# A change to a kernel

A Trainium2 kernel in raw Bass. Each change is traced through the code before it is run; then its result is given, and at the end why.

## The inputs

From the reference program:

~~~python
kernel_name = 'mk_rec_standalone_d1_rec_r8_f56a24'
_drawn_inputs = setup_inputs
def setup_inputs(seed: int=0):
    np.random.seed(seed)
    _w = jnp.asarray
    def _rec_inputs():
        import jax
        import jax.numpy as jnp
        _rk = jax.random.key(seed)
        r_users = jax.random.randint(jax.random.fold_in(_rk, 1), (1024,), 19, 49991, jnp.int32)
        return r_users
    r_users = _rec_inputs()
    def _L0_rec_setup():
        import jax, jax.numpy as jnp
        import numpy as np
        NUM_USERS = 6250
        NUM_ITEMS = 12500
        N_NODES = NUM_USERS + NUM_ITEMS
        NNZ = 250000
        LATENT = 64
        MINI = 16
        N_LAYERS = 3
        BATCH = 1024
        def _propagate(all_emb, rows, cols, vals):
            acc = all_emb
            x = all_emb
            for _ in range(N_LAYERS):
                x = jax.ops.segment_sum(vals[:, None] * x[cols], rows, num_segments=N_NODES)
                acc = acc + x
            return acc / (N_LAYERS + 1)
        def _upsample_nearest(x):
            idx = jnp.arange(LATENT) * MINI // LATENT
            return x[:, idx]
        key = jax.random.key(seed)
        ks = jax.random.split(key, 10)
        return {'emb_user': 0.1 * jax.random.normal(ks[0], (NUM_USERS, LATENT), jnp.float32), 'emb_item': 0.1 * jax.random.normal(ks[1], (NUM_ITEMS, LATENT), jnp.float32), 'bias_user': jnp.zeros((NUM_USERS, 1), jnp.float32), 'bias_item': jnp.zeros((NUM_ITEMS, 1), jnp.float32), 'mm_emb_user': 0.1 * jax.random.normal(ks[2], (NUM_USERS, MINI), jnp.float32), 'mm_emb_item': 0.1 * jax.random.normal(ks[3], (NUM_ITEMS, MINI), jnp.float32), 'graph_vals': jax.random.uniform(ks[4], (NNZ,), jnp.float32) / 32.0, 'users': jax.random.randint(ks[5], (BATCH,), 0, NUM_USERS, jnp.int32), 'graph_rows': jax.random.randint(ks[6], (NNZ,), 0, N_NODES, jnp.int32), 'graph_cols': jax.random.randint(ks[7], (NNZ,), 0, N_NODES, jnp.int32)}
    _L0_rec_all = _L0_rec_setup()
    _L0_rec_in = {k: v for k, v in _L0_rec_all.items() if k in ('emb_user', 'emb_item', 'bias_user', 'bias_item', 'mm_emb_user', 'mm_emb_item', 'graph_vals', 'graph_rows', 'graph_cols')}
    del _L0_rec_all
    return {'r_users': r_users, 'L0_rec_emb_user': _L0_rec_in['emb_user'], 'L0_rec_emb_item': _L0_rec_in['emb_item'], 'L0_rec_bias_user': _L0_rec_in['bias_user'], 'L0_rec_bias_item': _L0_rec_in['bias_item'], 'L0_rec_mm_emb_user': _L0_rec_in['mm_emb_user'], 'L0_rec_mm_emb_item': _L0_rec_in['mm_emb_item'], 'L0_rec_graph_vals': _L0_rec_in['graph_vals'], 'L0_rec_graph_rows': _L0_rec_in['graph_rows'], 'L0_rec_graph_cols': _L0_rec_in['graph_cols']}
def setup_inputs(seed=0):
    import zlib
    import numpy as np
    out = dict(_drawn_inputs(seed))
    spreads = {'L0_rec_bias_user': (0.0, 0.44), 'L0_rec_bias_item': (0.0, 0.1)}
    factors = {'L0_rec_emb_user': 8.0,
     'L0_rec_emb_item': 8.0,
     'L0_rec_mm_emb_user': 8.0,
     'L0_rec_mm_emb_item': 8.0,
     'L0_rec_graph_vals': 8.0}
    for name, (base, spread) in spreads.items():
        noise = np.random.default_rng([zlib.crc32(name.encode()), seed]).standard_normal(out[name].shape)
        drawn = base * np.exp(spread * noise) if base else spread * noise
        out[name] = jnp.asarray(drawn.astype(out[name].dtype))
    for name, factor in factors.items():
        out[name] = (out[name] * factor).astype(out[name].dtype)
    return out
~~~

## The kernel

This version passes the check below.

~~~python
from contextlib import ExitStack
import concourse.bass as bass
from concourse import mybir
FP32 = mybir.dt.float32
BF16 = mybir.dt.bfloat16
I32 = mybir.dt.int32
ALU = mybir.AluOpType
ACT = mybir.ActivationFunctionType
AX = mybir.AxisListType
P = 128
USERS, ITEMS, F, MINI = 6250, 12500, 64, 16
NODES = USERS + ITEMS
NNZ = 250000
BATCH = 1024
LAYERS = 3
TILES = -(-NODES // P)
TABLE = TILES * P
ZERO_ROW = TABLE - 1
TW = TILES + TILES % 2
SG = 14
SORT_ITERS = -(-NNZ // (P * 2 * SG))
T = SORT_ITERS * 2 * SG
EDGES = T * P
LAST_E = NNZ - (P - 1) * T
LOW = 16
HIGH = -(-TILES // LOW)
PACK = P // LOW
HG = 7 * PACK
HSLOTS = 5
HIST_ITERS = T // (HG * HSLOTS)
assert HIST_ITERS * HG * HSLOTS == T
UNITS = 2
UNIT = P // UNITS
LG = 8
RING = 2 * LG
K_LEAST = -(-(EDGES + (TILES - 1) * (UNIT - 1)) // P)
LAYER_ITERS = -(-K_LEAST // RING)
K = LAYER_ITERS * RING
UCOLS = -(-K * UNITS // P)
R_SLOTS = 8
AHEAD = 4
PS_SLOTS = 4
UTILES = -(-USERS // P)
U_LANES = USERS - (UTILES - 1) * P
I_FIRST = UTILES * P - USERS
I_TILES = (NODES // P) - UTILES
I_LAST = NODES - (NODES // P) * P
NB = 500
MT = BATCH // P
def build(nc, users, emb_u, emb_i, bias_u, bias_i, mm_u, mm_i, vals, rows, cols, out):
    table = nc.dram_tensor("table", [TABLE, F], FP32)
    slots = nc.dram_tensor("slots", [P * K, 4], I32)
    bias_parts = nc.dram_tensor("bias_parts", [3, ITEMS], BF16)
    unit_map = nc.dram_tensor("unit_map", [P, UCOLS], I32)
    user_rows = nc.dram_tensor("user_rows", [P * UTILES, F], FP32)
    table_v = table.rearrange("(p t) f -> p (t f)", p=P)
    slots_v = slots.rearrange("(p k) w -> p (k w)", p=P)
    out_v = out.rearrange("(p m) n -> p m n", m=MT)
    with ExitStack() as ctx:
        def sb(name, shape, dt):
            return ctx.enter_context(nc.sbuf_tensor(name, shape, dt))
        def sem(name):
            return ctx.enter_context(nc.semaphore(name))
        arena = sb("arena", [P, ITEMS], FP32)
        payload = arena[:, 0:4 * T].rearrange("p (t w) -> p t w", w=4)
        payload_i = payload.bitcast(I32)
        rows_i = arena[:, 4 * T:5 * T].bitcast(I32)
        cols_i = arena[:, 5 * T:6 * T].bitcast(I32)
        resident = arena[:, 0:4 * (K + RING)].bitcast(I32).rearrange("p (k w) -> p k w", w=4)
        below = arena[:, 4 * (K + RING):ITEMS].bitcast(BF16)[:, 0:UCOLS * TILES].rearrange(
            "p (j t) -> p j t", t=TILES)
        parts = arena[:, :].bitcast(BF16)
        items_12 = parts[:, 0:ITEMS]
        items_33 = parts[:, ITEMS:2 * ITEMS]
        rated = sb("rated", [P, MT, NB], FP32)
        flat = rated[:, :, :].rearrange("p m n -> p (m n)")
        vals_f = flat[:, 0:T]
        bits = flat[:, T:2 * T].bitcast(I32)
        new = sb("new", [P, TILES * F], FP32)
        total = sb("total", [P, TILES * F], FP32)
        new3 = new[:, :].rearrange("p (t f) -> p t f", f=F)
        items_3b = new[:, :].bitcast(BF16)[:, 0:ITEMS]
        flat_b = rated[:, :, :].rearrange("p m n -> p (m n)").bitcast(BF16)
        rest1 = flat[:, 0:1024].rearrange("p (n c) -> p n c", n=2)
        part2 = flat_b[:, 3072:4096].rearrange("p (n c) -> p n c", n=2)
        urest = flat[:, 2048:2048 + MT * P]
        hot_hl = total[:, 0:HSLOTS * HG * LOW].bitcast(BF16).rearrange(
            "p (s a c v) -> p s a c v", s=HSLOTS, a=2, c=HG)
        high_i = total[:, HSLOTS * HG * LOW:HSLOTS * HG * LOW + T].bitcast(I32)
        low_i = total[:, HSLOTS * HG * LOW + T:HSLOTS * HG * LOW + 2 * T].bitcast(I32)
        mini = sb("mini", [P, TILES, MINI], FP32)
        fill_sb = sb("fill_sb", [P, K // RING, 4], I32)
        unit_off = sb("unit_off", [1, P * UCOLS], I32)
        gathered = sb("gathered", [P, RING, F], FP32)
        spread = sb("spread", [P, R_SLOTS, P], FP32)
        ring = sb("ring", [P, 2, LG, 4], I32)
        ring_f = ring[:, :, :, :].bitcast(FP32)
        pay = sb("pay", [P, 2, SG, 4], I32)
        pay_f = pay[:, :, :, :].bitcast(FP32)
        onehot = sb("onehot", [P, 2 * SG, TW], BF16)
        picked = sb("picked", [P, SG, TW], BF16)
        rank = sb("rank", [P, 2, SG], FP32)
        rank_i = sb("rank_i", [P, SG], I32)
        rank_lo = sb("rank_lo", [P, SG], I32)
        rank_hi = sb("rank_hi", [P, SG], I32)
        place = sb("place", [P, 2, SG], I32)
        iota_i = sb("iota_i", [P, TW], I32)
        lane_i = sb("lane_i", [P, 1], I32)
        lane_f = sb("lane_f", [P, 1], FP32)
        iota_t = sb("iota_t", [P, TW], BF16)
        iota_l = sb("iota_l", [P, P], FP32)
        ident = sb("ident", [P, P], FP32)
        ones = sb("ones", [P, P], BF16)
        earlier = sb("earlier", [P, P], BF16)
        not_earlier = sb("not_earlier", [P, P], BF16)
        zeros = sb("zeros", [P, TW], FP32)
        zeros_b = sb("zeros_b", [P, TW], BF16)
        ones_row = sb("ones_row", [1, P], FP32)
        filled = sb("filled", [P, TW], I32)
        units = sb("units", [P, TW], FP32)
        upto = sb("upto", [P, TW], FP32)
        base = sb("base", [P, 2, TW], FP32)
        unit_no = sb("unit_no", [P, UCOLS], I32)
        unit_tile = sb("unit_tile", [P, UCOLS], FP32)
        unit_word = sb("unit_word", [P, UCOLS], I32)
        who = sb("who", [P, MT], I32)
        who_f = sb("who_f", [P, 4, MT], FP32)
        who_i = sb("who_i", [P, 4, MT], I32)
        who_bias = sb("who_bias", [P, MT], FP32)
        who_emb = sb("who_emb", [P, MT, F], FP32)
        staging = onehot[:, :, :].rearrange("p c t -> p (c t)").bitcast(FP32)
        istage = staging[:, 0:1024].rearrange("p (n q o f) -> p n q o f", n=2, q=4, o=2)
        ustage = staging[:, 1024:2048].rearrange("p (m o f) -> p m o f", m=MT, o=2)
        spread_b = spread[:, :, :].rearrange("p r l -> p (r l)").bitcast(BF16)
        gathered_b = gathered[:, :, :].rearrange("p r f -> p (r f)").bitcast(BF16)
        u1 = spread_b[:, 0:MT * P]
        u2 = spread_b[:, MT * P:2 * MT * P]
        u3 = gathered_b[:, 0:MT * P]
        u12 = gathered_b[:, MT * P:2 * MT * P]
        u3b = sb("u3b", [P, MT * P], BF16)
        bias_f = sb("bias_f", [125, ITEMS // 125], FP32)
        bias_r = sb("bias_r", [125, ITEMS // 125], FP32)
        bias_p = sb("bias_p", [125, 3, ITEMS // 125], BF16)
        same_high = sb("same_high", [P, PACK, LOW], FP32)
        own_high = sb("own_high", [P, HIGH, LOW], FP32)
        group_i = sb("group_i", [P, 2], I32)
        group_f = sb("group_f", [P, 2], FP32)
        block_i = sb("block_i", [P, PACK, LOW], I32)
        blocks = sb("blocks", [P, PACK, LOW], FP32)
        diagonal = sb("diagonal", [P, LOW], FP32)
        by_tile = sb("by_tile", [P, HIGH, LOW], FP32)
        high_no = sb("high_no", [P, HIGH, LOW], I32)
        ones_f = sb("ones_f", [P, P], FP32)
        psum = ctx.enter_context(nc.psum_tensor("psum", [P, 8, 512], FP32))
        pairs = psum[:, 2, 0:P]
        counts = psum[:, 0, 0:HIGH * LOW]
        running = psum[:, 1, 0:2 * TW]
        s_const = sem("s_const")
        s_blank = sem("s_blank")
        s_rows = sem("s_rows")
        s_cols = sem("s_cols")
        s_vals = sem("s_vals")
        s_emb = sem("s_emb")
        s_mini = sem("s_mini")
        s_x0 = sem("s_x0")
        s_dve = sem("s_dve")
        s_ready = sem("s_ready")
        s_fill = sem("s_fill")
        s_filled = sem("s_filled")
        s_hot = sem("s_hot")
        s_tiled = sem("s_tiled")
        s_counts = sem("s_counts")
        s_hotused = sem("s_hotused")
        s_base = sem("s_base")
        s_oh = sem("s_oh")
        s_ranked = sem("s_ranked")
        s_read = sem("s_read")
        s_copy = sem("s_copy")
        s_conv = sem("s_conv")
        s_place = sem("s_place")
        s_scat = [sem(f"s_scat{h}") for h in range(2)]
        s_pace = sem("s_pace")
        s_dvepace = sem("s_dvepace")
        s_uword = sem("s_uword")
        s_umap = sem("s_umap")
        s_uoff = sem("s_uoff")
        s_table = sem("s_table")
        s_tot = sem("s_tot")
        s_clean = sem("s_clean")
        s_head = sem("s_head")
        s_rest = sem("s_rest")
        s_pay = sem("s_pay")
        s_g = [sem(f"s_g{c}") for c in range(RING)]
        s_spread = sem("s_spread")
        s_chunk = sem("s_chunk")
        s_add = sem("s_add")
        s_who = sem("s_who")
        s_whoidx = sem("s_whoidx")
        s_whobias = sem("s_whobias")
        s_urows = sem("s_urows")
        s_uemb = sem("s_uemb")
        s_ut = sem("s_ut")
        s_stage = sem("s_stage")
        s_it = sem("s_it")
        s_bias = sem("s_bias")
        s_biasp = sem("s_biasp")
        s_biasd = sem("s_biasd")
        s_biast = sem("s_biast")
        s_part1 = sem("s_part1")
        s_rest1 = sem("s_rest1")
        s_part2 = sem("s_part2")
        s_part3 = sem("s_part3")
        s_placed = sem("s_placed")
        s_ustage = sem("s_ustage")
        s_u = sem("s_u")
        s_rate = sem("s_rate")
        s_sig = sem("s_sig")
        s_out = [sem(f"s_out{m}") for m in range(MT)]
        batches = [[(0, UTILES + 4 * n, 4)] for n in range(I_TILES // 4)] + [[(0, UTILES - 1, 1), (1, TILES - 2, 2)]]
        columns = [[(0, I_FIRST + 4 * P * n, 4 * P)] for n in range(I_TILES // 4)] + \
            [[(U_LANES, 0, I_FIRST), (P, ITEMS - I_LAST - P, P + I_LAST)]]
        def width(n):
            return sum(k for _, _, k in batches[n]) * P
        block = ctx.enter_context(nc.Block())
        @block.sync
        def _(sp):
            sp.wait_ge(s_blank, 1)
            sp.dma_start(rows_i[0:P - 1, :], rows[0:(P - 1) * T].rearrange("(p t) -> p t", t=T)).then_inc(s_rows, 16)
            sp.dma_start(rows_i[P - 1:P, 0:LAST_E], rows[(P - 1) * T:NNZ].rearrange("(p t) -> p t", p=1)).then_inc(s_rows, 16)
            sp.wait_ge(s_blank, 2)
            sp.dma_start(cols_i[0:P - 1, :], cols[0:(P - 1) * T].rearrange("(p t) -> p t", t=T)).then_inc(s_cols, 16)
            sp.dma_start(cols_i[P - 1:P, 0:LAST_E], cols[(P - 1) * T:NNZ].rearrange("(p t) -> p t", p=1)).then_inc(s_cols, 16)
            sp.wait_ge(s_fill, 2)
            for n in range(RING):
                w = 4 * (K // RING)
                sp.dma_start(slots_v[:, n * w:(n + 1) * w], fill_sb[:, :, :].rearrange("p k w -> p (k w)")).then_inc(s_filled, 16)
            sp.wait_ge(s_blank, 4)
            for dst, ue, ie, s in ((new3, emb_u, emb_i, s_emb), (mini[:, :, :], mm_u, mm_i, s_mini)):
                sp.dma_start(dst[:, 0:UTILES - 1, :], ue[0:(UTILES - 1) * P, :].rearrange("(t p) f -> p t f", p=P)).then_inc(s, 16)
                sp.dma_start(dst[0:U_LANES, UTILES - 1, :], ue[(UTILES - 1) * P:USERS, :]).then_inc(s, 16)
                sp.dma_start(dst[U_LANES:P, UTILES - 1, :], ie[0:I_FIRST, :]).then_inc(s, 16)
                sp.dma_start(dst[:, UTILES:UTILES + I_TILES, :], ie[I_FIRST:I_FIRST + I_TILES * P, :].rearrange("(t p) f -> p t f", p=P)).then_inc(s, 16)
                sp.dma_start(dst[0:I_LAST, TILES - 1, :], ie[I_FIRST + I_TILES * P:ITEMS, :]).then_inc(s, 16)
            sp.wait_ge(s_x0, 1)
            sp.dma_start(table_v, new[:, :]).then_inc(s_table, 16)
            sp.wait_ge(s_uword, 1)
            sp.dma_start(unit_map[:, :], unit_word[:, :]).then_inc(s_umap, 16)
            sp.wait_ge(s_umap, 16)
            sp.dma_start(unit_off[0:1, :], unit_map.rearrange("(o p) j -> o (p j)", o=1)).then_inc(s_uoff, 16)
            sp.wait_ge(s_biasp, 1)
            for k in range(3):
                sp.dma_start(bias_parts[k:k + 1, :].rearrange("o (p n) -> (o p) n", p=125), bias_p[:, k, :]).then_inc(s_biasd, 16)
            for h in range(2):
                sp.wait_ge(s_scat[h], 16 * SG * SORT_ITERS)
            res = arena[:, 0:4 * (K + RING)].bitcast(I32)
            sp.dma_start(res[:, 0:4 * RING], slots_v[:, 0:4 * RING]).then_inc(s_head, 16)
            sp.dma_start(res[:, 4 * RING:4 * K], slots_v[:, 4 * RING:4 * K]).then_inc(s_rest, 16)
            sp.dma_start(res[:, 4 * K:4 * (K + RING)], slots_v[:, 0:4 * RING]).then_inc(s_rest, 16)
            with sp.Fori(1, LAYERS) as layer:
                sp.wait_ge(s_add, layer * (K * UNITS) + UNITS * PS_SLOTS)
                sp.dma_start(table_v, new[:, :]).then_inc(s_table, 16)
            sp.wait_ge(s_tot, LAYERS + 1)
            sp.dma_start(user_rows.rearrange("(p t) f -> p (t f)", p=P), total[:, 0:UTILES * F]).then_inc(s_urows, 16)
            sp.wait_ge(s_biasd, 48)
            sp.dma_start(items_3b[F:F + 3, :], bias_parts[:, :]).then_inc(s_biast, 16)
            with sp.Fori(0, ITEMS // NB) as j:
                for m in range(MT):
                    sp.wait_ge(s_sig, j * MT + (MT + m + 1))
                    sp.dma_start(out_v[:, m, bass.ds(j * NB, NB)], rated[:, m, :]).then_inc(s_out[m], 16)
            for m in range(MT):
                sp.wait_ge(s_out[m], 16 * (ITEMS // NB))
        @block.scalar
        def _(act):
            act.wait_ge(s_blank, 3)
            act.dma_start(vals_f[0:P - 1, :], vals[0:(P - 1) * T].rearrange("(p t) -> p t", t=T)).then_inc(s_vals, 16)
            act.dma_start(vals_f[P - 1:P, 0:LAST_E], vals[(P - 1) * T:NNZ].rearrange("(p t) -> p t", p=1)).then_inc(s_vals, 16)
            act.dma_start(bias_f[:, :], bias_i.rearrange("(p n) -> p n", p=125)).then_inc(s_bias, 16)
            act.dma_start(who[:, :], users.rearrange("(p m) -> p m", m=MT)).then_inc(s_who, 16)
            act.wait_ge(s_tot, LAYERS + 1)
            def stage(n):
                if n >= 2:
                    act.wait_ge(s_it, n - 1)
                for q, t, k in batches[n]:
                    last = nc.scalar.activation(
                        istage[:, n % 2, q:q + k, :, :],
                        total[:, t * F:(t + k) * F].rearrange("p (t o f) -> p t o f", t=k, o=1).broadcast_to([P, k, 2, F]),
                        ACT.Copy, scale=1.0 / (LAYERS + 1))
                last.then_inc(s_stage, 1)
            stage(0)
            for n in range(len(batches)):
                if n + 1 < len(batches):
                    stage(n + 1)
                act.wait_ge(s_it, n + 1)
                for c, a, w in columns[n]:
                    last = nc.scalar.activation(items_12[:, a:a + w], psum[:, n % 2, c:c + w], ACT.Copy)
                last.then_inc(s_part1, 1)
                act.wait_ge(s_rest1, n + 1)
                w = width(n)
                if n >= 2:
                    act.wait_ge(s_placed, n - 1)
                nc.scalar.activation(part2[:, n % 2, 0:w], rest1[:, n % 2, 0:w], ACT.Copy).then_inc(s_part2, 1)
            act.wait_ge(s_uemb, 16 * MT)
            nc.scalar.activation(ustage, who_emb[:, :, :].rearrange("p m (o f) -> p m o f", o=1).broadcast_to([P, MT, 2, F]),
                                 ACT.Copy, scale=1.0 / (LAYERS + 1)).then_inc(s_ustage, 1)
            act.wait_ge(s_whobias, 16 * MT)
            act.sem_inc(s_sig, MT)
            def rate(j, first):
                for m in range(MT):
                    act.wait_ge(s_rate, j * MT + (m + 1))
                    if not first:
                        act.wait_ge(s_out[m], j * 16)
                    nc.scalar.activation(rated[:, m, :], psum[:, m, 0:NB], ACT.Sigmoid,
                                         bias=who_bias[:, m:m + 1]).then_inc(s_sig, 1)
            rate(0, True)
            with act.Fori(1, ITEMS // NB) as j:
                rate(j, False)
        @block.gpsimd
        def _(pool):
            pool.iota(iota_i[:, :], pattern=[[1, TW]], base=0, channel_multiplier=0).then_inc(s_const, 1)
            pool.iota(lane_i[:, :], pattern=[[1, 1]], base=0, channel_multiplier=1).then_inc(s_const, 1)
            pool.iota(block_i[:, :, :], pattern=[[1, PACK], [0, LOW]], base=0, channel_multiplier=0).then_inc(s_const, 1)
            pool.iota(high_no[:, :, :], pattern=[[1, HIGH], [0, LOW]], base=0, channel_multiplier=0).then_inc(s_const, 1)
            pool.iota(unit_no[:, :], pattern=[[1, UCOLS]], base=0, channel_multiplier=UCOLS).then_inc(s_const, 1)
            pool.memset(fill_sb[:, :, 1:4], 0).then_inc(s_fill, 1)
            pool.memset(fill_sb[:, :, 0:1], ZERO_ROW).then_inc(s_fill, 1)
            pool.wait_ge(s_emb, 16 * 5)
            pool.wait_ge(s_mini, 16 * 5)
            new4 = new[:, :].rearrange("p (t r) -> p t r", r=F // MINI)
            small = mini[:, :, :].rearrange("p t (f o) -> p (t f) o", o=1).broadcast_to([P, TILES * MINI, F // MINI])
            pool.tensor_tensor(new4, new4, small, ALU.add).then_inc(s_x0, 1)
            pool.wait_ge(s_filled, 16 * RING)
            with pool.Fori(0, SORT_ITERS) as i:
                for h in range(2):
                    pool.wait_ge(s_place, i * 2 + (h + 1))
                    pool.sem_inc(s_pace, 1)
                    for c in range(SG):
                        pool.indirect_dma_start(
                            out=slots[:, :], out_offset=bass.IndirectOffsetOnAxis(ap=place[:, h, c:c + 1], axis=0),
                            in_=pay[:, h, c, :], in_offset=None).then_inc(s_scat[h], 16)
            with pool.Fori(0, LAYERS) as layer:
                pool.wait_ge(s_table, layer * 16 + 16)
                pool.sem_inc(s_pace, 1)
                with pool.Fori(0, LAYER_ITERS) as i:
                    for h in range(2):
                        pool.wait_ge(s_pay, (layer * LAYER_ITERS + i) * 2 + (h + 1))
                        pool.sem_inc(s_pace, 1)
                        for c in range(LG):
                            pool.indirect_dma_start(
                                out=gathered[:, h * LG + c, :], out_offset=None, in_=table[:, :],
                                in_offset=bass.IndirectOffsetOnAxis(ap=ring[:, h, c, 0:1], axis=0)).then_inc(s_g[h * LG + c], 16)
            pool.wait_ge(s_whoidx, 1)
            for m in range(MT):
                pool.indirect_dma_start(
                    out=who_bias[:, m:m + 1], out_offset=None, in_=bias_u[:, :],
                    in_offset=bass.IndirectOffsetOnAxis(ap=who_i[:, 0, m:m + 1], axis=0)).then_inc(s_whobias, 16)
            pool.wait_ge(s_urows, 16)
            for m in range(MT):
                pool.indirect_dma_start(
                    out=who_emb[:, m, :], out_offset=None, in_=user_rows[:, :],
                    in_offset=bass.IndirectOffsetOnAxis(ap=who_i[:, 3, m:m + 1], axis=0)).then_inc(s_uemb, 16)
        @block.vector
        def _(dve):
            chain = [0]
            def link(ins):
                chain[0] += 1
                ins.then_inc(s_dve, 1)
                dve.wait_ge(s_dve, chain[0])
            nc.vector.memset(rows_i[96:P, LAST_E:T], ZERO_ROW).then_inc(s_blank, 1)
            nc.vector.memset(cols_i[96:P, LAST_E:T], ZERO_ROW).then_inc(s_blank, 1)
            nc.vector.memset(vals_f[96:P, LAST_E:T], 0.0).then_inc(s_blank, 1)
            nc.vector.memset(new3[:, TILES - 1, :], 0.0)
            nc.vector.memset(mini[:, TILES - 1, :], 0.0)
            link(nc.vector.memset(ones_row[:, :], 1.0))
            dve.sem_inc(s_blank, 1)
            nc.vector.memset(ones[:, :], 1.0)
            nc.vector.memset(zeros[:, :], 0.0)
            nc.vector.memset(zeros_b[:, :], 0.0)
            nc.vector.memset(u3b[F:F + 3, :], 1.0)
            dve.wait_ge(s_const, 5)
            nc.vector.tensor_copy(lane_f[:, :], lane_i[:, :])
            nc.vector.tensor_copy(iota_t[:, :], iota_i[:, :])
            link(nc.vector.tensor_copy(iota_l[:, :], iota_i[:, 0:P]))
            nc.vector.tensor_scalar(ident[:, :], iota_l[:, :], lane_f[:, 0:1], None, ALU.is_equal)
            nc.vector.tensor_scalar(earlier[:, :], iota_l[:, :], lane_f[:, 0:1], None, ALU.is_gt)
            nc.vector.tensor_scalar(not_earlier[:, :], iota_l[:, :], lane_f[:, 0:1], None, ALU.is_le).then_inc(s_ready, 1)
            nc.vector.tensor_scalar(group_i[:, 0:1], lane_i[:, :], LOW.bit_length() - 1, None, ALU.logical_shift_right)
            nc.vector.tensor_scalar(group_i[:, 1:2], lane_i[:, :], LOW - 1, None, ALU.bitwise_and)
            link(nc.vector.memset(ones_f[:, :], 1.0))
            link(nc.vector.tensor_copy(group_f[:, :], group_i[:, :]))
            nc.vector.tensor_scalar(same_high[:, :, :], block_i[:, :, :], group_f[:, 0:1], None, ALU.is_equal)
            nc.vector.tensor_scalar(own_high[:, :, :], high_no[:, :, :], group_f[:, 1:2], None, ALU.is_equal)
            dve.wait_ge(s_rows, 32)
            nc.vector.tensor_scalar(high_i, rows_i, 7 + LOW.bit_length() - 1, None, ALU.logical_shift_right)
            link(nc.vector.tensor_scalar(low_i, rows_i, 7, LOW - 1, ALU.logical_shift_right, ALU.bitwise_and))
            def hot_group(i, q, first):
                if not first:
                    dve.wait_ge(s_hotused, i * HSLOTS + (q + 1 - HSLOTS))
                for a, of in enumerate((high_i, low_i)):
                    of = of[:, bass.ds(i * (HG * HSLOTS) + q * HG, HG)].rearrange("p (c o) -> p c o", o=1)
                    last = nc.vector.tensor_tensor(
                        hot_hl[:, q, a, :, :], of.broadcast_to([P, HG, LOW]),
                        iota_l[:, 0:LOW].rearrange("p (o v) -> p o v", o=1).broadcast_to([P, HG, LOW]), ALU.is_equal)
                last.then_inc(s_hot, 1)
            for q in range(HSLOTS):
                hot_group(0, q, True)
            with dve.Fori(1, HIST_ITERS) as i:
                for q in range(HSLOTS):
                    hot_group(i, q, False)
            dve.wait_ge(s_vals, 32)
            nc.vector.tensor_copy(payload[:, :, 1], vals_f)
            link(nc.vector.tensor_scalar(bits, rows_i, 7, None, ALU.logical_shift_right))
            link(nc.vector.tensor_copy(payload[:, :, 3], bits))
            link(nc.vector.tensor_scalar(bits, rows_i, P - 1, None, ALU.bitwise_and))
            link(nc.vector.tensor_copy(payload[:, :, 2], bits))
            dve.wait_ge(s_cols, 32)
            nc.vector.tensor_scalar(bits, cols_i, 7, None, ALU.logical_shift_right)
            link(nc.vector.tensor_scalar(rows_i, cols_i, P - 1, None, ALU.bitwise_and))
            link(nc.vector.scalar_tensor_tensor(payload_i[:, :, 0], rows_i, float(TILES), bits, ALU.mult, ALU.add))
            dve.wait_ge(s_hotused, HIST_ITERS * HSLOTS)
            link(nc.vector.tensor_tensor(blocks[:, :, :], pairs.rearrange("p (c v) -> p c v", c=PACK), same_high[:, :, :], ALU.mult))
            link(nc.vector.tensor_reduce(diagonal[:, :], blocks[:, :, :].rearrange("p c v -> p v c"), AX.X, ALU.add))
            nc.vector.tensor_tensor(by_tile[:, :, :], own_high[:, :, :],
                                    diagonal[:, :].rearrange("p (o v) -> p o v", o=1).broadcast_to([P, HIGH, LOW]),
                                    ALU.mult).then_inc(s_tiled, 1)
            dve.wait_ge(s_counts, 1)
            link(nc.vector.tensor_scalar(filled[:, :], counts[:, 0:TW], float(UNIT - 1), None, ALU.add))
            link(nc.vector.tensor_scalar(filled[:, :], filled[:, :], UNIT.bit_length() - 1, None, ALU.logical_shift_right))
            link(nc.vector.tensor_copy(units[:, :], filled[:, :]))
            link(nc.vector.tensor_tensor_scan(upto[:, :], units[:, :], zeros[:, :], 0.0, ALU.add, ALU.add))
            link(nc.vector.tensor_tensor(base[:, 0, :], upto[:, :], units[:, :], ALU.subtract))
            nc.vector.tensor_scalar(base[:, 1, :], base[:, 0, :], float(UNIT), None, ALU.mult)
            nc.vector.tensor_scalar(base[:, 0, :], base[:, 0, :], float(UNIT), None, ALU.mult).then_inc(s_base, 1)
            def hot(h, c):
                nc.vector.tensor_scalar(onehot[:, c, :], iota_t[:, :], pay_f[:, h, c, 3:4], None,
                                        ALU.is_equal)
                nc.vector.tensor_scalar(onehot[:, c + 1, :], iota_t[:, :], pay_f[:, h, c + 1, 3:4], None,
                                        ALU.is_equal).then_inc(s_oh, 1)
            def rank_group(i, h, first):
                if not first:
                    dve.wait_ge(s_scat[h], i * (16 * SG))
                nc.vector.tensor_copy(pay[:, h, :, :], payload_i[:, bass.ds(i * (2 * SG) + h * SG, SG), :]).then_inc(s_copy, 1)
                dve.wait_ge(s_copy, i * 2 + (h + 1))
                hot(h, 0)
                for c in range(0, SG, 2):
                    if c + 2 < SG:
                        hot(h, c + 2)
                    dve.wait_ge(s_ranked, i * SG + (h * SG + c) // 2 + 1)
                    for e in range(2):
                        last = nc.vector.tensor_tensor_reduce(
                            out=picked[:, c + e, :], in0=running[:, e * TW:(e + 1) * TW], in1=onehot[:, c + e, :], scale=1.0,
                            scalar=0.0, op0=ALU.mult, op1=ALU.add, accum_out=rank[:, h, c + e:c + e + 1])
                    last.then_inc(s_read, 1)
                dve.wait_ge(s_read, i * SG + (h + 1) * SG // 2)
                nc.vector.tensor_copy(rank_i[:, :], rank[:, h, :]).then_inc(s_conv, 1)
                dve.wait_ge(s_conv, (i * 2 + h) * 2 + 1)
                nc.vector.tensor_scalar(rank_lo[:, :], rank_i[:, :], P - 1, None, ALU.bitwise_and)
                nc.vector.tensor_scalar(rank_hi[:, :], rank_i[:, :], 7, None, ALU.logical_shift_right).then_inc(s_conv, 1)
                dve.wait_ge(s_conv, (i * 2 + h) * 2 + 2)
                nc.vector.scalar_tensor_tensor(place[:, h, :], rank_lo[:, :], float(K), rank_hi[:, :],
                                               ALU.mult, ALU.add).then_inc(s_place, 1)
            for h in range(2):
                rank_group(0, h, True)
            with dve.Fori(1, SORT_ITERS) as i:
                for h in range(2):
                    rank_group(i, h, False)
            n_b = unit_no[:, :].rearrange("p (j o) -> p j o", o=1).broadcast_to([P, UCOLS, TILES])
            u_b = upto[:, 0:TILES].rearrange("p (o t) -> p o t", o=1).broadcast_to([P, UCOLS, TILES])
            link(nc.vector.tensor_tensor(below, u_b, n_b, ALU.is_le))
            link(nc.vector.tensor_reduce(unit_tile[:, :], below, AX.X, ALU.add))
            nc.vector.tensor_scalar(unit_word[:, :], unit_tile[:, :], float(TILES - 1), float(F),
                                    ALU.min, ALU.mult).then_inc(s_uword, 1)
            dve.wait_ge(s_who, 16)
            link(nc.vector.tensor_copy(who_f[:, 0, :], who[:, :]))
            link(nc.vector.tensor_scalar(who_f[:, 1, :], who_f[:, 0, :], 0.0, float(USERS), ALU.is_lt, ALU.mult))
            link(nc.vector.tensor_tensor(who_f[:, 2, :], who_f[:, 0, :], who_f[:, 1, :], ALU.add))
            link(nc.vector.tensor_scalar(who_i[:, 0, :], who_f[:, 2, :], 0.0, float(USERS - 1), ALU.max, ALU.min))
            nc.vector.tensor_scalar(who_i[:, 1, :], who_i[:, 0, :], P - 1, None, ALU.bitwise_and)
            link(nc.vector.tensor_scalar(who_i[:, 2, :], who_i[:, 0, :], 7, None, ALU.logical_shift_right))
            nc.vector.scalar_tensor_tensor(who_i[:, 3, :], who_i[:, 1, :], float(UTILES), who_i[:, 2, :],
                                           ALU.mult, ALU.add).then_inc(s_whoidx, 1)
            dve.wait_ge(s_bias, 16)
            link(nc.vector.tensor_copy(bias_p[:, 0, :], bias_f[:, :]))
            link(nc.vector.tensor_tensor(bias_r[:, :], bias_f[:, :], bias_p[:, 0, :], ALU.subtract))
            link(nc.vector.tensor_copy(bias_p[:, 1, :], bias_r[:, :]))
            nc.vector.tensor_tensor(bias_p[:, 2, :], bias_r[:, :], bias_p[:, 1, :], ALU.subtract).then_inc(s_biasp, 1)
            dve.wait_ge(s_x0, 1)
            nc.vector.tensor_copy(total[:, :], new[:, :]).then_inc(s_tot, 1)
            dve.sem_inc(s_add, UNITS * PS_SLOTS)
            dve.wait_ge(s_head, 16)
            for h in range(2):
                nc.vector.tensor_copy(ring[:, h, :, :], resident[:, h * LG:(h + 1) * LG, :]).then_inc(s_pay, 1)
            def values(n):
                h, c = n // LG % 2, n % LG
                nc.vector.tensor_scalar(spread[:, n % R_SLOTS, :], iota_l[:, :], ring_f[:, h, c, 2:3],
                                        ring_f[:, h, c, 1:2], ALU.is_equal, ALU.mult).then_inc(s_spread, 1)
            dve.wait_ge(s_pay, 1)
            for n in range(AHEAD):
                values(n)
            dve.wait_ge(s_rest, 32)
            dve.wait_ge(s_uoff, 16)
            with dve.Fori(0, LAYERS) as layer:
                dve.wait_ge(s_table, layer * 16 + 16)
                dve.wait_ge(s_tot, layer + 1)
                nc.vector.memset(new[:, :], 0.0).then_inc(s_clean, 1)
                dve.wait_ge(s_clean, layer + 1)
                dve.sem_inc(s_dvepace, 1)
                with dve.Fori(0, LAYER_ITERS) as i:
                    done = (layer * LAYER_ITERS + i) * RING
                    for h in range(2):
                        dve.wait_ge(s_pay, (layer * LAYER_ITERS + i) * 2 + (h + 2))
                        _, at = nc.values_load_multi_w_load_instructions(
                            unit_off[0:1, bass.ds(i * (RING * UNITS) + h * LG * UNITS, LG * UNITS)],
                            engines=(mybir.EngineType.DVE,), min_val=0, max_val=(TILES - 1) * F,
                            skip_runtime_bounds_check_because="the chip clamps each to (TILES - 1) * F above")
                        for c in range(0, LG, 2):
                            n = h * LG + c
                            dve.wait_ge(s_chunk, done + (n + 2))
                            for k in range(2 * UNITS):
                                dve.wait_ge(s_add, done * UNITS + (UNITS * (PS_SLOTS + n) + k))
                                tile = new[:, bass.ds(at[c * UNITS + k], F)]
                                nc.vector.tensor_tensor(tile, tile, psum[:, (n % PS_SLOTS) * UNITS + k, 0:F],
                                                        ALU.add).then_inc(s_add, 1)
                                if k < 2:
                                    values(n + AHEAD + k)
                        nc.vector.tensor_copy(ring[:, h, :, :], resident[:, bass.ds(i * RING + (RING + h * LG), LG), :]).then_inc(s_pay, 1)
                dve.wait_ge(s_add, (layer + 1) * (K * UNITS) + UNITS * PS_SLOTS)
                nc.vector.tensor_tensor(total[:, :], total[:, :], new[:, :], ALU.add).then_inc(s_tot, 1)
            dve.wait_ge(s_tot, LAYERS + 1)
            for n in range(len(batches)):
                dve.wait_ge(s_part1, n + 1)
                for c, a, w in columns[n]:
                    last = nc.vector.tensor_tensor(rest1[:, n % 2, c:c + w], psum[:, n % 2, c:c + w],
                                                   items_12[:, a:a + w], ALU.subtract)
                last.then_inc(s_rest1, 1)
                dve.wait_ge(s_part2, n + 1)
                for c, a, w in columns[n]:
                    nc.vector.tensor_copy(items_12[F:P, a:a + w], part2[F:P, n % 2, c:c + w])
                    last = nc.vector.tensor_tensor(items_33[:, a:a + w], rest1[:, n % 2, c:c + w],
                                                   part2[:, n % 2, c:c + w], ALU.subtract)
                last.then_inc(s_part3, 1)
                dve.wait_ge(s_part3, n + 1)
                for c, a, w in columns[n]:
                    last = nc.vector.tensor_copy(items_3b[0:F, a:a + w], items_33[0:F, a:a + w])
                last.then_inc(s_placed, 1)
            dve.wait_ge(s_ut, 1)
            users_p = psum[:, 2:4, :].rearrange("p a c -> p (a c)")
            link(nc.vector.tensor_copy(u1, users_p))
            link(nc.vector.tensor_tensor(urest, users_p, u1, ALU.subtract))
            link(nc.vector.tensor_copy(u2, urest))
            nc.vector.tensor_copy(u12[0:F, :], u1[0:F, :])
            nc.vector.tensor_copy(u12[F:P, :], u2[F:P, :])
            link(nc.vector.tensor_tensor(u3, urest, u2, ALU.subtract))
            nc.vector.tensor_copy(u3b[0:F, :], u3[0:F, :]).then_inc(s_u, 1)
        @block.tensor
        def _(pe):
            pe.wait_ge(s_ready, 1)
            pe.matmul(pairs, ones[:, :], zeros_b[:, 0:P], start=True, stop=True, skip_group_check=True)
            with pe.Fori(0, HIST_ITERS) as i:
                for q in range(HSLOTS):
                    pe.wait_ge(s_hot, i * HSLOTS + (q + 1))
                    for c in range(0, HG, PACK):
                        high, low = (hot_hl[:, q, a, c:c + PACK, :].rearrange("p c v -> p (c v)") for a in range(2))
                        last = pe.matmul(pairs, high, low, start=False, stop=True, skip_group_check=True)
                    last.then_inc(s_hotused, 1)
            pe.wait_ge(s_tiled, 1)
            pe.matmul(counts, ones_f[:, :], by_tile[:, :, :].rearrange("p h l -> p (h l)"), start=True, stop=True).then_inc(s_counts, 1)
            pe.wait_ge(s_base, 1)
            pe.matmul(running, ones_row[:, :], base[0:1, :, :].rearrange("p a t -> p (a t)"), start=True, stop=True, skip_group_check=True)
            with pe.Fori(0, SORT_ITERS) as i:
                for h in range(2):
                    for c in range(0, SG, 2):
                        n = (h * SG + c) // 2 + 1
                        pair = onehot[:, c:c + 2, :].rearrange("p a t -> p (a t)")
                        pe.wait_ge(s_oh, i * SG + n)
                        pe.matmul(running, earlier[:, :], pair, start=False, stop=True, skip_group_check=True)
                        pe.matmul(running[:, TW:2 * TW], ones[:, :], onehot[:, c, :], start=False, stop=True, skip_group_check=True).then_inc(s_ranked, 1)
                        pe.wait_ge(s_read, i * SG + n)
                        pe.matmul(running, not_earlier[:, :], pair, start=False, stop=True, skip_group_check=True)
                        pe.matmul(running[:, 0:TW], ones[:, :], onehot[:, c + 1, :], start=False, stop=True, skip_group_check=True)
            with pe.Fori(0, LAYERS) as layer:
                with pe.Fori(0, LAYER_ITERS) as i:
                    done = (layer * LAYER_ITERS + i) * RING
                    for n in range(RING):
                        pe.wait_ge(s_spread, done + (n + 1))
                        pe.wait_ge(s_g[n], (layer * LAYER_ITERS + i) * 16 + 16)
                        pe.wait_ge(s_add, done * UNITS + UNITS * (n + 1))
                        for u in range(UNITS):
                            a, b = u * UNIT, (u + 1) * UNIT
                            last = pe.matmul(psum[:, (n % PS_SLOTS) * UNITS + u, 0:F], spread[a:b, n % R_SLOTS, :],
                                             gathered[a:b, n, :], start=True, stop=True)
                        last.then_inc(s_chunk, 1)
            pe.wait_ge(s_tot, LAYERS + 1)
            for n in range(len(batches)):
                pe.wait_ge(s_stage, n + 1)
                if n >= 2:
                    pe.wait_ge(s_rest1, n - 1)
                for q in range(width(n) // P):
                    last = pe.transpose(psum[:, n % 2, q * P:(q + 1) * P],
                                        istage[:, n % 2, q, :, :].rearrange("p o f -> p (o f)"), ident[:, :])
                last.then_inc(s_it, 1)
            pe.wait_ge(s_ustage, 1)
            for m in range(MT):
                last = pe.transpose(psum[:, 2 + m // 4, m % 4 * P:(m % 4 + 1) * P],
                                    ustage[:, m, :, :].rearrange("p o f -> p (o f)"), ident[:, :])
            last.then_inc(s_ut, 1)
            pe.wait_ge(s_placed, len(batches))
            pe.wait_ge(s_u, 1)
            pe.wait_ge(s_biast, 16)
            with pe.Fori(0, ITEMS // NB) as j:
                cols_j = bass.ds(j * NB, NB)
                for m in range(MT):
                    pe.wait_ge(s_sig, j * MT + (m + 1))
                    of, rows_m = psum[:, m, 0:NB], slice(m * P, (m + 1) * P)
                    pe.matmul(of, u1[:, rows_m], items_12[:, cols_j], start=True, stop=False)
                    pe.matmul(of, u2[:, rows_m], items_12[:, cols_j], start=False, stop=False)
                    pe.matmul(of, u3[:, rows_m], items_12[:, cols_j], start=False, stop=False)
                    pe.matmul(of, u12[:, rows_m], items_33[:, cols_j], start=False, stop=False)
                    pe.matmul(of, u3b[0:F + 3, rows_m], items_3b[0:F + 3, cols_j], start=False, stop=True).then_inc(s_rate, 1)
_INS = ["r_users", "L0_rec_emb_user", "L0_rec_emb_item", "L0_rec_bias_user", "L0_rec_bias_item",
        "L0_rec_mm_emb_user", "L0_rec_mm_emb_item", "L0_rec_graph_vals", "L0_rec_graph_rows",
        "L0_rec_graph_cols"]
def kernel(**inputs):
    import numpy as _np
    import concourse.bacc as _bacc
    from concourse import mybir as _mybir
    from concourse.bass_utils import run_bass_kernel_spmd as _run
    nc = _bacc.Bacc("TRN2", target_bir_lowering=False, num_devices=1)
    arrays, args = {}, []
    for name in _INS:
        a = _np.ascontiguousarray(inputs[name])
        if name == "L0_rec_bias_item":
            a = a.reshape(-1)
        arrays[name] = a
        args.append(nc.dram_tensor(name, a.shape, _mybir.dt.from_np(a.dtype), kind="ExternalInput").ap())
    args.append(nc.dram_tensor("out", (BATCH, ITEMS), _mybir.dt.float32, kind="ExternalOutput").ap())
    build(nc, *args)
    r = _run(nc, [arrays], core_ids=[0])
    return r.results[0]["out"]
~~~

## The check

Each version is built for the chip and then run in the instruction-level simulator with its race detector on. The run must end, and the outputs must be finite and agree with the reference within bounds. A version can fail by a data race, a semaphore race, a deadlock, NaN or inf, wrong values, a read of memory that it has not written, or a refusal by the build. The simulator fills memory that was never written with NaN and refuses most reads of bytes that still belong to an earlier tile.

## Change 1, to the kernel above

~~~diff
--- before.py
+++ after.py
@@ -20,6 +20,9 @@
 SG = 14
 SORT_ITERS = -(-NNZ // (P * 2 * SG))
 T = SORT_ITERS * 2 * SG
+X0_TILES = 3
+X0_ITERS = TILES // X0_TILES
+assert X0_ITERS * X0_TILES == TILES and X0_ITERS + 1 < SORT_ITERS
 EDGES = T * P
 LAST_E = NNZ - (P - 1) * T
 LOW = 16
@@ -85,9 +88,11 @@
         part2 = flat_b[:, 3072:4096].rearrange("p (n c) -> p n c", n=2)
         urest = flat[:, 2048:2048 + MT * P]
         hot_hl = total[:, 0:HSLOTS * HG * LOW].bitcast(BF16).rearrange(
-            "p (s a c v) -> p s a c v", s=HSLOTS, a=2, c=HG)
+            "p (s a g v c) -> p s a g v c", s=HSLOTS, a=2, v=LOW, c=PACK)
         high_i = total[:, HSLOTS * HG * LOW:HSLOTS * HG * LOW + T].bitcast(I32)
         low_i = total[:, HSLOTS * HG * LOW + T:HSLOTS * HG * LOW + 2 * T].bitcast(I32)
+        high_b = rated[:, :, :].rearrange("p m n -> p (m n)").bitcast(BF16)[:, 2 * T:3 * T]
+        low_b = rated[:, :, :].rearrange("p m n -> p (m n)").bitcast(BF16)[:, 3 * T:4 * T]
         mini = sb("mini", [P, TILES, MINI], FP32)
         fill_sb = sb("fill_sb", [P, K // RING, 4], I32)
         unit_off = sb("unit_off", [1, P * UCOLS], I32)
@@ -141,15 +146,16 @@
         bias_f = sb("bias_f", [125, ITEMS // 125], FP32)
         bias_r = sb("bias_r", [125, ITEMS // 125], FP32)
         bias_p = sb("bias_p", [125, 3, ITEMS // 125], BF16)
-        same_high = sb("same_high", [P, PACK, LOW], FP32)
+        same_chunk = sb("same_chunk", [P, LOW, PACK], FP32)
         own_high = sb("own_high", [P, HIGH, LOW], FP32)
         group_i = sb("group_i", [P, 2], I32)
         group_f = sb("group_f", [P, 2], FP32)
-        block_i = sb("block_i", [P, PACK, LOW], I32)
-        blocks = sb("blocks", [P, PACK, LOW], FP32)
+        block_i = sb("block_i", [P, LOW, PACK], I32)
+        blocks = sb("blocks", [P, LOW, PACK], FP32)
         diagonal = sb("diagonal", [P, LOW], FP32)
         by_tile = sb("by_tile", [P, HIGH, LOW], FP32)
         high_no = sb("high_no", [P, HIGH, LOW], I32)
+        value_no = sb("value_no", [P, HG // PACK, LOW, PACK], BF16)
         ones_f = sb("ones_f", [P, P], FP32)
         psum = ctx.enter_context(nc.psum_tensor("psum", [P, 8, 512], FP32))
         pairs = psum[:, 2, 0:P]
@@ -241,7 +247,7 @@
                 sp.dma_start(dst[U_LANES:P, UTILES - 1, :], ie[0:I_FIRST, :]).then_inc(s, 16)
                 sp.dma_start(dst[:, UTILES:UTILES + I_TILES, :], ie[I_FIRST:I_FIRST + I_TILES * P, :].rearrange("(t p) f -> p t f", p=P)).then_inc(s, 16)
                 sp.dma_start(dst[0:I_LAST, TILES - 1, :], ie[I_FIRST + I_TILES * P:ITEMS, :]).then_inc(s, 16)
-            sp.wait_ge(s_x0, 1)
+            sp.wait_ge(s_x0, X0_ITERS)
             sp.dma_start(table_v, new[:, :]).then_inc(s_table, 16)
             sp.wait_ge(s_uword, 1)
             sp.dma_start(unit_map[:, :], unit_word[:, :]).then_inc(s_umap, 16)
@@ -318,16 +324,13 @@
         def _(pool):
             pool.iota(iota_i[:, :], pattern=[[1, TW]], base=0, channel_multiplier=0).then_inc(s_const, 1)
             pool.iota(lane_i[:, :], pattern=[[1, 1]], base=0, channel_multiplier=1).then_inc(s_const, 1)
-            pool.iota(block_i[:, :, :], pattern=[[1, PACK], [0, LOW]], base=0, channel_multiplier=0).then_inc(s_const, 1)
+            pool.iota(block_i[:, :, :], pattern=[[0, LOW], [1, PACK]], base=0, channel_multiplier=0).then_inc(s_const, 1)
             pool.iota(high_no[:, :, :], pattern=[[1, HIGH], [0, LOW]], base=0, channel_multiplier=0).then_inc(s_const, 1)
             pool.iota(unit_no[:, :], pattern=[[1, UCOLS]], base=0, channel_multiplier=UCOLS).then_inc(s_const, 1)
+            for q in range(HSLOTS):
+                pool.memset(hot_hl[:, q, 0, :, HIGH:LOW, :], 0.0).then_inc(s_const, 1)
             pool.memset(fill_sb[:, :, 1:4], 0).then_inc(s_fill, 1)
             pool.memset(fill_sb[:, :, 0:1], ZERO_ROW).then_inc(s_fill, 1)
-            pool.wait_ge(s_emb, 16 * 5)
-            pool.wait_ge(s_mini, 16 * 5)
-            new4 = new[:, :].rearrange("p (t r) -> p t r", r=F // MINI)
-            small = mini[:, :, :].rearrange("p t (f o) -> p (t f) o", o=1).broadcast_to([P, TILES * MINI, F // MINI])
-            pool.tensor_tensor(new4, new4, small, ALU.add).then_inc(s_x0, 1)
             pool.wait_ge(s_filled, 16 * RING)
             with pool.Fori(0, SORT_ITERS) as i:
                 for h in range(2):
@@ -376,30 +379,33 @@
             nc.vector.memset(zeros[:, :], 0.0)
             nc.vector.memset(zeros_b[:, :], 0.0)
             nc.vector.memset(u3b[F:F + 3, :], 1.0)
-            dve.wait_ge(s_const, 5)
+            dve.wait_ge(s_const, 5 + HSLOTS)
             nc.vector.tensor_copy(lane_f[:, :], lane_i[:, :])
             nc.vector.tensor_copy(iota_t[:, :], iota_i[:, :])
             link(nc.vector.tensor_copy(iota_l[:, :], iota_i[:, 0:P]))
+            for g in range(HG // PACK):
+                nc.vector.tensor_copy(value_no[:, g, :, :], iota_l[:, 0:LOW].rearrange("p (v o) -> p v o", o=1).broadcast_to([P, LOW, PACK]))
             nc.vector.tensor_scalar(ident[:, :], iota_l[:, :], lane_f[:, 0:1], None, ALU.is_equal)
             nc.vector.tensor_scalar(earlier[:, :], iota_l[:, :], lane_f[:, 0:1], None, ALU.is_gt)
             nc.vector.tensor_scalar(not_earlier[:, :], iota_l[:, :], lane_f[:, 0:1], None, ALU.is_le).then_inc(s_ready, 1)
-            nc.vector.tensor_scalar(group_i[:, 0:1], lane_i[:, :], LOW.bit_length() - 1, None, ALU.logical_shift_right)
-            nc.vector.tensor_scalar(group_i[:, 1:2], lane_i[:, :], LOW - 1, None, ALU.bitwise_and)
+            nc.vector.tensor_scalar(group_i[:, 0:1], lane_i[:, :], PACK - 1, None, ALU.bitwise_and)
+            nc.vector.tensor_scalar(group_i[:, 1:2], lane_i[:, :], PACK.bit_length() - 1, None, ALU.logical_shift_right)
             link(nc.vector.memset(ones_f[:, :], 1.0))
             link(nc.vector.tensor_copy(group_f[:, :], group_i[:, :]))
-            nc.vector.tensor_scalar(same_high[:, :, :], block_i[:, :, :], group_f[:, 0:1], None, ALU.is_equal)
+            nc.vector.tensor_scalar(same_chunk[:, :, :], block_i[:, :, :], group_f[:, 0:1], None, ALU.is_equal)
             nc.vector.tensor_scalar(own_high[:, :, :], high_no[:, :, :], group_f[:, 1:2], None, ALU.is_equal)
             dve.wait_ge(s_rows, 32)
             nc.vector.tensor_scalar(high_i, rows_i, 7 + LOW.bit_length() - 1, None, ALU.logical_shift_right)
             link(nc.vector.tensor_scalar(low_i, rows_i, 7, LOW - 1, ALU.logical_shift_right, ALU.bitwise_and))
+            nc.vector.tensor_copy(high_b, high_i)
+            link(nc.vector.tensor_copy(low_b, low_i))
             def hot_group(i, q, first):
                 if not first:
                     dve.wait_ge(s_hotused, i * HSLOTS + (q + 1 - HSLOTS))
-                for a, of in enumerate((high_i, low_i)):
-                    of = of[:, bass.ds(i * (HG * HSLOTS) + q * HG, HG)].rearrange("p (c o) -> p c o", o=1)
-                    last = nc.vector.tensor_tensor(
-                        hot_hl[:, q, a, :, :], of.broadcast_to([P, HG, LOW]),
-                        iota_l[:, 0:LOW].rearrange("p (o v) -> p o v", o=1).broadcast_to([P, HG, LOW]), ALU.is_equal)
+                for a, (of, most) in enumerate(((high_b, HIGH), (low_b, LOW))):
+                    of = of[:, bass.ds(i * (HG * HSLOTS) + q * HG, HG)].rearrange("p (g o c) -> p g o c", o=1, c=PACK)
+                    last = nc.vector.tensor_tensor(hot_hl[:, q, a, :, 0:most, :], of.broadcast_to([P, HG // PACK, most, PACK]),
+                                                   value_no[:, :, 0:most, :], ALU.is_equal)
                 last.then_inc(s_hot, 1)
             for q in range(HSLOTS):
                 hot_group(0, q, True)
@@ -417,8 +423,8 @@
             link(nc.vector.tensor_scalar(rows_i, cols_i, P - 1, None, ALU.bitwise_and))
             link(nc.vector.scalar_tensor_tensor(payload_i[:, :, 0], rows_i, float(TILES), bits, ALU.mult, ALU.add))
             dve.wait_ge(s_hotused, HIST_ITERS * HSLOTS)
-            link(nc.vector.tensor_tensor(blocks[:, :, :], pairs.rearrange("p (c v) -> p c v", c=PACK), same_high[:, :, :], ALU.mult))
-            link(nc.vector.tensor_reduce(diagonal[:, :], blocks[:, :, :].rearrange("p c v -> p v c"), AX.X, ALU.add))
+            link(nc.vector.tensor_tensor(blocks[:, :, :], pairs.rearrange("p (v c) -> p v c", c=PACK), same_chunk[:, :, :], ALU.mult))
+            link(nc.vector.tensor_reduce(diagonal[:, :], blocks[:, :, :], AX.X, ALU.add))
             nc.vector.tensor_tensor(by_tile[:, :, :], own_high[:, :, :],
                                     diagonal[:, :].rearrange("p (o v) -> p o v", o=1).broadcast_to([P, HIGH, LOW]),
                                     ALU.mult).then_inc(s_tiled, 1)
@@ -460,7 +466,19 @@
                                                ALU.mult, ALU.add).then_inc(s_place, 1)
             for h in range(2):
                 rank_group(0, h, True)
-            with dve.Fori(1, SORT_ITERS) as i:
+            dve.wait_ge(s_emb, 16 * 5)
+            dve.wait_ge(s_mini, 16 * 5)
+            new4 = new[:, :].rearrange("p (t r) -> p t r", r=F // MINI)
+            small = mini[:, :, :].rearrange("p t (f o) -> p (t f) o", o=1)
+            w = X0_TILES * MINI
+            with dve.Fori(1, X0_ITERS + 1) as i:
+                for h in range(2):
+                    rank_group(i, h, False)
+                    if h == 0:
+                        part = bass.ds(i * w - w, w)
+                        nc.vector.tensor_tensor(new4[:, part, :], new4[:, part, :],
+                                                small[:, part, :].broadcast_to([P, w, F // MINI]), ALU.add).then_inc(s_x0, 1)
+            with dve.Fori(X0_ITERS + 1, SORT_ITERS) as i:
                 for h in range(2):
                     rank_group(i, h, False)
             n_b = unit_no[:, :].rearrange("p (j o) -> p j o", o=1).broadcast_to([P, UCOLS, TILES])
@@ -483,7 +501,7 @@
             link(nc.vector.tensor_tensor(bias_r[:, :], bias_f[:, :], bias_p[:, 0, :], ALU.subtract))
             link(nc.vector.tensor_copy(bias_p[:, 1, :], bias_r[:, :]))
             nc.vector.tensor_tensor(bias_p[:, 2, :], bias_r[:, :], bias_p[:, 1, :], ALU.subtract).then_inc(s_biasp, 1)
-            dve.wait_ge(s_x0, 1)
+            dve.wait_ge(s_x0, X0_ITERS)
             nc.vector.tensor_copy(total[:, :], new[:, :]).then_inc(s_tot, 1)
             dve.sem_inc(s_add, UNITS * PS_SLOTS)
             dve.wait_ge(s_head, 16)
@@ -558,8 +576,8 @@
             with pe.Fori(0, HIST_ITERS) as i:
                 for q in range(HSLOTS):
                     pe.wait_ge(s_hot, i * HSLOTS + (q + 1))
-                    for c in range(0, HG, PACK):
-                        high, low = (hot_hl[:, q, a, c:c + PACK, :].rearrange("p c v -> p (c v)") for a in range(2))
+                    for g in range(HG // PACK):
+                        high, low = (hot_hl[:, q, a, g, :, :].rearrange("p v c -> p (v c)") for a in range(2))
                         last = pe.matmul(pairs, high, low, start=False, stop=True, skip_group_check=True)
                     last.then_inc(s_hotused, 1)
             pe.wait_ge(s_tiled, 1)
~~~

### Trace

1. The hunks in order.
 - Constants: `X0_TILES = 3`, `X0_ITERS = TILES // X0_TILES`, one assert.
 - `hot_hl` is re-viewed as (s a g v c). New bf16 views `high_b`, `low_b` lie over `rated`.
 - `same_high` becomes `same_chunk` [P, LOW, PACK]; `block_i` and `blocks` are transposed; `value_no` is a new SBUF tensor.
 - SP waits `s_x0` for `X0_ITERS`.
 - Pool: new `block_i` pattern, five memsets into `hot_hl` on `s_const`; the embedding add and its waits are removed.
 - DVE: `s_const` wait raised, `value_no` filled, masks changed, `high_b`/`low_b` casts, new `hot_group`, new `blocks`/`diagonal`, the add moved into a split sort loop, `s_x0` wait raised.
 - PE: the histogram matmuls index `g`.

2. Constants. NODES is 18750, so TILES is 147, TABLE 18816, TW 148. SORT_ITERS is 70 and T is 1960. X0_ITERS is 49, 49*3 = 147, and 50 < 70, so the assert holds. HIGH is 10, PACK 8, HG 56, HIST_ITERS 7, K 2032, UCOLS 32.

3. Does `value_no` fit? It takes 7*16*8*2 = 1792 bytes per partition. The other new tensors keep their sizes (512 each). The sum in bytes:
 - `arena` 50000, `rated` 16000, `new` and `total` 37632 each, `mini` 9408: 150672.
 - `fill_sb` 2032, `unit_off` 16384, `gathered` 4096, `spread` 4096, `ring` and `pay` 704: 177984.
 - `onehot` 8288, `picked` 4144, the rank and place tensors 392: 190808.
 - The iotas, lanes, identities, masks, zeros and `ones_row`: 194896.
 - `filled` through `unit_word`: 198240. The `who` tensors 2368, `u3b` 2048, the bias tensors 1400: 204056.
 - The histogram helpers with `ones_f` 4048: 208104. With `value_no`: 209896.

 Rounding each tensor to 32 bytes adds about 380, giving about 210280. The Trainium skill gives about 208 KiB usable. About 2.5 KB remain, so it fits.

4. Where do `high_b` and `low_b` sit? `rated` is 4000 fp32, or 8000 bf16. `high_b` is bf16 3920..5879, which is fp32 1960..2939; `low_b` is bf16 5880..7839, which is fp32 2940..3919. Both lie inside `bits = flat[:, T:2 * T]`, and neither touches `vals_f` at fp32 0..1959, where the ACT queue's DMA may still be landing. `bits` is first written by `link(nc.vector.tensor_scalar(bits, rows_i, 7, ...))`, after every `hot_group`. Can that write overtake the last read of `low_b`? Both are DVE instructions, and `nc.vector.tensor_copy(payload[:, :, 1], vals_f)` lies between them. The Trainium skill states that the next DVE operation does not start until the pipe has emptied; its warning concerns reading fresh writes, not overwriting bytes already consumed. No conflict there.

5. Fresh reads at the casts. `high_i` is written, then `low_i` under `link`, whose wait also covers the earlier instruction on the in-order DVE. `tensor_copy(high_b, high_i)` follows that wait, and `link(nc.vector.tensor_copy(low_b, low_i))` closes both casts before the first hot group. `value_no` reads `iota_l` after its `link`, and several links follow before its first use. `group_i` is followed by `link(memset(ones_f))` before it is copied.

6. `hot_group` operands. `high_b[:, ds(i*280 + q*56, 56)]` becomes [P,7,1,8], broadcast to [P,7,10,8]. The last slice starts at 6*280+4*56 = 1904 and ends at 1960 = T. Output and `value_no` slices are [P,7,10,8] for a=0 and [P,7,16,8] for a=1. That is three free dims at most, and the skill describes `tensor_tensor` as three 3-D patterns. All are in SBUF, bf16, starting at partition 0, so the two-input quadrant hang does not apply. Values 0..15 are exact in bf16.

7. Are all weight columns defined? For a=0 DVE writes v 0..9 only. Pool writes v 10..15 in all five slots by `pool.memset(hot_hl[:, q, 0, :, HIGH:LOW, :], 0.0)`. The largest row id, `ZERO_ROW` 18815, gives 146 >> 4 = 9, below HIGH, so nothing is lost. Five iotas and five memsets raise `s_const` to 10, and `dve.wait_ge(s_const, 5 + HSLOTS)` needs exactly 10, the full total, so no partial count can meet it. PE reads after `s_hot`, which DVE raises after that wait, so the zeros are ordered before PE too. Slot reuse still waits `s_hotused` at i*5+(q+1-5), and the zero columns are never rewritten during the histogram. `total` is overwritten only after `s_hotused` reaches 35.

8. Histogram arithmetic. The output partition is m = v*8+c, the column is v'*8+c'. Entries with c = c' count. `group_f[:,0]` is lane & 7 = c; `block_i` with `[[0, LOW],[1, PACK]]` holds c'; so `same_chunk` keeps c' = c. `pairs` viewed "(v c)" matches. The reduce over the last axis sums c', leaving `diagonal[m, v']`. `own_high` compares h with lane >> 3 = v. Lanes 80..127 have v of 10 or more: their `diagonal` is zero and they match no h. `counts` comes out as h*16+v', as before. The orientation is consistent; only one PSUM input appears in the `blocks` product.

9. The moved add. `new4` is [P,2352,4]; w = 48. Trip i=1 takes 0..47, i=25 takes 1152..1199, i=49 takes 2304..2351. All 2352 groups are covered once. `small[:, part, :]` is [P,48,1], broadcast to [P,48,4]. Subtraction in `bass.ds(i * w - w, w)` is new in form, and the printed lines do not show its handling; the range is never negative. Loads are ordered by `dve.wait_ge(s_emb, 16 * 5)` and the `s_mini` twin, placed on DVE before the loop.

10. Who needed Pool's removed waits? Pool's remaining work uses `s_filled`, `s_place`, `s_table`, `s_pay`, `s_whoidx` and `s_urows`; none touches `new` or `mini`. SP stores `new` after `s_x0` is 49 and DVE copies it to `total` after 49. Only DVE raises it, 49 times.

11. Can it lock? DVE waits for `s_emb` after the two trip-0 groups. SP reaches those DMAs after `s_blank` 4 and `s_fill` 2, both raised early and independent of the sort. SP then blocks on 49, while DVE, PE and Pool sort with `s_copy`, `s_place`, `s_scat`, needing nothing from SP beyond `s_filled`, `s_emb` and `s_mini`, already issued. `s_uword` comes after the loop.

12. Loop split. Trips run 0, 1..49, 50..69: seventy in all, matching PE's and Pool's loops. Waits use the true i, so counts continue: at i=50, h=0, `s_copy` awaits 101. The added instruction leaves `rank`, `pay` and `onehot` alone.

13. Weighing. No fault was met. The riskiest access is `high_b`/`low_b` over `bits`, closed by the in-order DVE and the place of the first `bits` write after the last `hot_group`; the SBUF margin and the `ds` subtraction leave small doubt. The forecast is a pass.

Verdict before the run: it passes the check (chance of passing: 88 in 100).

### Result

The version failed with a data race.

~~~text
RaceCondition: Single-core race (core 0)
WRITE(rated) without proper synchronization with prior op READ(rated) which is DVE instruction #94, but this WRITE is only synchronized with DVE instructions through #93.
Prior Instruction I-763 : DVE TensorTensor out=[dt.bfloat16@total_set:[[18816, 128], [128, 7], [1, 80]]] in=[dt.bfloat16@rated_set:R[DVE_tmp_770][[8000, 128], [8, 7], [0, 10], [1, 8]], dt.bfloat16@value_no_set:[[896, 128], [128, 7], [1, 80]]] op=AluOpType.is_equal 
Current Instruction I-849 : DVE TensorScalarPtr out=[dt.int32@rated_set+1960:[[4000, 128], [1, 1960]]] in=[dt.int32@arena_set+7840:[[12500, 128], [1, 1960]], 7] op0=AluOpType.logical_shift_right reverse0=False op1=AluOpType.bypass reverse1=False apply_transpose=False is_tensor_scalar_addr=False is_scalar_tensor_tensor=False is_tensor_tensor_scan=False negate_second_output=False  update:S[s_dve]++1
~~~

## Trying a fix

The WRITE is `link(nc.vector.tensor_scalar(bits, rows_i, 7, ...))`, fp32 words 1960..3919 of `rated`. The prior READ is `hot_group` with a=0 (10 * 8 = 80 columns), slot q=0, reading `high_b`. Thirty-three DVE instructions precede the groups, each group has two, so #93 ends group 29 and #94 opens group 30, trip i=6. The last wait of `hot_group`, i=6 and q=4, asks `s_hotused` for 30, which covers groups 0..29 only. Groups 30..34 read `high_b` and `low_b` with no later wait. The change put these views over `bits`; before it, the groups read `high_i` and `low_i` in `total`. The repair needs DVE to wait for all 35 groups before that write. Their own `s_hot` supplies this without waiting for the matmuls, and the views keep their place.

~~~diff
--- before.py
+++ after.py
@@ -415,4 +415,5 @@
             dve.wait_ge(s_vals, 32)
             nc.vector.tensor_copy(payload[:, :, 1], vals_f)
+            dve.wait_ge(s_hot, HIST_ITERS * HSLOTS)
             link(nc.vector.tensor_scalar(bits, rows_i, 7, None, ALU.logical_shift_right))
             link(nc.vector.tensor_copy(payload[:, :, 3], bits))
~~~

`s_hot` is raised once per group, by DVE only, so 7 * 5 = 35 is its full total. The last raise sits on the last reader of `low_b`, #103, and follows every reader of `high_b`. All of them are issued before the new wait, so it cannot lock, and later `bits` writes follow linked ones. No space is added. The remaining risk is a fault hidden behind this stop, chiefly the moved embedding add and its register-held slices; its counts and coverage come out right. Chance of passing: 88 in 100.

The patched version passed the check.

The run confirms the missing order for the check; it was not run on a chip. The patch cures the fault for the check and keeps the whole change. It gives up only the freedom to issue the first `bits` write before the last groups finish. One statement is too wide: of "with no later wait", `dve.wait_ge(s_hotused, HIST_ITERS * HSLOTS)` does follow, but after the `bits` writes; moved ahead of them, it would also serve.

## Why change 1 failed

For this pair, an overwrite by DVE of bytes that an earlier DVE instruction read had to be ordered by a semaphore. The message shows it, but not for every pair: the passing kernel scales `base[:, 0, :]` in place right after another read of it. Before the change nothing had read `bits` ahead of that write. On a chip, the Trainium skill's PSUM page gives VectorE's queue as strict FIFO, and the `payload[:, :, 1]` copy stands between.

On a chip. Only the checker objects to this; by the code and the pages no harm to the result on a chip follows (not run).

The trace in hindsight. The conclusion of step 4 is wrong for the check; the places it gives for the views are right. It asked about the right pair and closed it with "the next DVE operation does not start until the pipe has emptied", which assumed that the race detector accepts DVE queue order for this overwrite. The Trainium skill's Vector engine page also says that a next operation that is not held starts earlier, which the step left out.

The printed code hinted at the stricter rule: `rank_group` puts waits on `s_copy`, `s_read` and `s_conv` between DVE's own instructions, although those guard fresh reads. Asking which semaphore value covers the last reads before the first `bits` write would have shown the gap.

Step 13 repeats the error by naming this access as closed by the in-order DVE. The byte sum in step 3 and the `s_const` count in step 7 hold.

To carry over. When a change lays a newly read view over a scratch buffer, find the semaphore wait that covers the last read before the scratch's next write; the check can ask for one even where both are on the same engine. A wait that trails by a ring of five slots leaves the last five groups uncovered.
